# Replicating the near-tile source indices through a DRAM scratch and broadcast DMAs instead of TensorE matmuls and ScalarE copies

A Trainium2 kernel in raw Bass, reviewed for correctness before it was run.

## The reference

~~~python
import numpy as np
import jax
import jax.numpy as jnp
def _softmax(x, axis=-1):
    return jax.nn.softmax(x, axis=axis)
def _gelu(x):
    return jax.nn.gelu(x, approximate=True)
def _silu(x):
    return jax.nn.silu(x)
def _sigmoid(x):
    return jax.nn.sigmoid(x)
def _layernorm(x, axis=-1, eps=1e-05):
    m = jnp.mean(x, axis=axis, keepdims=True)
    v = jnp.var(x, axis=axis, keepdims=True)
    return (x - m) / jnp.sqrt(v + eps)
def _scatter_add(tgt, idx, src, axis=0):
    return tgt.at[idx].add(src)
def _segment_sum(src, seg, n):
    return jax.ops.segment_sum(src, seg, n)
kernel_name = 'mk_gnn_resnorm_d1_gnn_r8_422397'
def setup_inputs(seed: int=0):
    np.random.seed(seed)
    _w = jnp.asarray
    def _rec_inputs():
        import jax
        import jax.numpy as jnp
        _gk = jax.random.key(seed)
        x = -6.415e-05 + 1 * jax.random.normal(jax.random.fold_in(_gk, 1), (1250, 512), jnp.float32)
        src = jax.random.randint(jax.random.fold_in(_gk, 2), (40000,), 0, 1250, jnp.int32)
        dst = jax.random.randint(jax.random.fold_in(_gk, 3), (40000,), 0, 1250, jnp.int32)
        _o = jnp.argsort(dst, stable=True)
        src = src[_o]
        dst = dst[_o]
        edge_weight1 = -0.00598325 + 0.997157 * jax.random.normal(jax.random.fold_in(_gk, 12), (40000, 1), jnp.float32)
        return (x, src, dst, edge_weight1)
    x, src, dst, edge_weight1 = _rec_inputs()
    def _L0_gnn_setup():
        import jax, jax.numpy as jnp
        import numpy as np
        N, D, E, L = (2500, 512, 20000, 4)
        BN_EPS = 1e-05
        def _gine_layer(x, src, dst, edge_attr, eps, We, be, W1, b1, gamma, beta, W2, b2):
            e = edge_attr @ We + be
            m = jax.nn.relu(x[src] + e)
            agg = jax.ops.segment_sum(m, dst, num_segments=x.shape[0])
            h = ((1.0 + eps) * x + agg) @ W1 + b1
            mu = jnp.mean(h, axis=0)
            var = jnp.mean(jnp.square(h - mu), axis=0)
            h = (h - mu) * jax.lax.rsqrt(var + BN_EPS) * gamma + beta
            h = jax.nn.relu(h)
            return jax.nn.relu(h @ W2 + b2)
        key = jax.random.key(seed)
        ks = jax.random.split(key, 10)
        x = jax.random.normal(ks[0], (N, D), dtype=jnp.float32)
        edge_index = jax.random.randint(ks[1], (2, E), 0, N, dtype=jnp.int64)
        edge_attr = jax.random.normal(ks[2], (E, 1), dtype=jnp.float32)
        s1 = 1.0 / np.sqrt(D)
        params = {'eps': jnp.zeros((L,), jnp.float32), 'We': jax.random.normal(ks[3], (L, 1, D), jnp.float32) * 1.0, 'be': jnp.zeros((L, D), jnp.float32), 'W1': jax.random.normal(ks[4], (L, D, D), jnp.float32) * s1, 'b1': jnp.zeros((L, D), jnp.float32), 'gamma': jnp.ones((L, D), jnp.float32), 'beta': jnp.zeros((L, D), jnp.float32), 'W2': jax.random.normal(ks[5], (L, D, D), jnp.float32) * s1, 'b2': jnp.zeros((L, D), jnp.float32)}
        return {'x': x, 'edge_index': edge_index, 'edge_attr': edge_attr, **params}
    _L0_gnn_all = _L0_gnn_setup()
    _L0_gnn_in = {k: v for k, v in _L0_gnn_all.items() if k in ('eps', 'We', 'be', 'W1', 'b1', 'gamma', 'beta', 'W2', 'b2')}
    del _L0_gnn_all
    return {'x': x, 'src': src, 'dst': dst, 'edge_weight1': edge_weight1, 'L0_gnn_eps': _L0_gnn_in['eps'], 'L0_gnn_We': _L0_gnn_in['We'], 'L0_gnn_be': _L0_gnn_in['be'], 'L0_gnn_W1': _L0_gnn_in['W1'], 'L0_gnn_b1': _L0_gnn_in['b1'], 'L0_gnn_gamma': _L0_gnn_in['gamma'], 'L0_gnn_beta': _L0_gnn_in['beta'], 'L0_gnn_W2': _L0_gnn_in['W2'], 'L0_gnn_b2': _L0_gnn_in['b2']}
def reference(x, src, dst, edge_weight1, L0_gnn_eps, L0_gnn_We, L0_gnn_be, L0_gnn_W1, L0_gnn_b1, L0_gnn_gamma, L0_gnn_beta, L0_gnn_W2, L0_gnn_b2):
    import jax
    import jax.numpy as jnp
    def _L0_gnn_ref(x, edge_index, edge_attr, eps, We, be, W1, b1, gamma, beta, W2, b2):
        import jax, jax.numpy as jnp
        import numpy as np
        N, D, E, L = (2500, 512, 20000, 4)
        BN_EPS = 1e-05
        def _gine_layer(x, src, dst, edge_attr, eps, We, be, W1, b1, gamma, beta, W2, b2):
            e = edge_attr @ We + be
            m = jax.nn.relu(x[src] + e)
            agg = jax.ops.segment_sum(m, dst, num_segments=x.shape[0])
            h = ((1.0 + eps) * x + agg) @ W1 + b1
            mu = jnp.mean(h, axis=0)
            var = jnp.mean(jnp.square(h - mu), axis=0)
            h = (h - mu) * jax.lax.rsqrt(var + BN_EPS) * gamma + beta
            h = jax.nn.relu(h)
            return jax.nn.relu(h @ W2 + b2)
        src, dst = (edge_index[0], edge_index[1])
        for l in range(L):
            x = _gine_layer(x, src, dst, edge_attr, eps[l], We[l], be[l], W1[l], b1[l], gamma[l], beta[l], W2[l], b2[l])
        return x
    edge_index = jnp.stack([src, dst])
    x = _layernorm(x + _L0_gnn_ref(x, edge_index, edge_weight1, L0_gnn_eps, L0_gnn_We, L0_gnn_be, L0_gnn_W1, L0_gnn_b1, L0_gnn_gamma, L0_gnn_beta, L0_gnn_W2, L0_gnn_b2), axis=-1)
    return x
_drawn_inputs = setup_inputs
def setup_inputs(seed=0):
    import zlib
    import numpy as np
    out = dict(_drawn_inputs(seed))
    spreads = {'L0_gnn_eps': (0.0, 2.0),
     'L0_gnn_be': (0.0, 0.1),
     'L0_gnn_b1': (0.0, 2.0),
     'L0_gnn_gamma': (1.0, 0.2),
     'L0_gnn_beta': (0.0, 0.1),
     'L0_gnn_b2': (0.0, 0.1)}
    factors = {}
    for name, (base, spread) in spreads.items():
        noise = np.random.default_rng([zlib.crc32(name.encode()), seed]).standard_normal(out[name].shape)
        drawn = base * np.exp(spread * noise) if base else spread * noise
        out[name] = jnp.asarray(drawn.astype(out[name].dtype))
    for name, factor in factors.items():
        out[name] = (out[name] * factor).astype(out[name].dtype)
    return out
~~~

## The kernel before

This version passed the check below.

Parts that the change does not touch are left out, as marked.

~~~python
import itertools
import numpy as np
import concourse.bass as bass
from concourse import mybir
from contextlib import ExitStack
def gnn_layers(nc, x_pad, src_t, src_late, dst_t, w_t, We, be, W1, W2, b2, vectors, eps, out):
    fp32 = mybir.dt.float32
    bf16 = mybir.dt.bfloat16
    fp32r = mybir.dt.float32r
    i32 = mybir.dt.int32
    u8 = mybir.dt.uint8
    fp16 = mybir.dt.float16
    ALU = mybir.AluOpType
    ACT = mybir.ActivationFunctionType
    P = 128
    L, D, _ = W1.shape
    C = D // P
    N = out.shape[0]
    BLOCKS = x_pad.shape[0] // P
    T_PAD = src_t.shape[1]
    EDGES = 32 * N
    WIN, RUN, MARGIN = 32, 4, 16
    PAIR = 16
    WINDOWS = PAIR // RUN
    STEP = 2 * PAIR
    HALF = P // 2
    T = -(-EDGES // P)
    LAST = T - (BLOCKS - 1) * STEP
    assert T_PAD == BLOCKS * STEP and STEP * P == P * EDGES // N
    QUADS = STEP // 4
    EPS = 1e-05
    TAIL = N - (BLOCKS - 1) * P + MARGIN
    WARM = 4
    GAP = 2
    GUARD = 2 * P
    PLACED = HALF + 2 * MARGIN
    table = nc.dram_tensor("node_table", (N, D), fp32, kind="Internal").ap()
# ... lines 38 to 43 left out
    RUNS = list(range(0, PAIR, RUN))
    PARTS = 2
    SHORT = LAST - PAIR
    SHORT_RUNS = [-(-SHORT * g // WINDOWS) for g in range(WINDOWS)]
    FINAL = quads_of(0, RUNS, PAIR, [4] * 4) + quads_of(1, SHORT_RUNS, SHORT, [SHORT - 6, 3, 2, 1])
# ... lines 49 to 52 left out
    ROW_TILES = [13, 14, 15]
    ROW_BYTES = 4 * D
    ROW_GUARD, ROW_PIECE = 192, 32
    AT_ONCE = 4
    SORTED = range(BLOCKS - 1)
    LONG = 8
    LONG_A_STEP = STEP // LONG
    LONG_RUNS = LONG_A_STEP * len(SORTED)
    SORTED_TILES = LONG * LONG_RUNS
    NEAR_BLOCKS = [3, 4, 5, 6, 7, 8]
    RESERVED = 2
    USED = P - RESERVED
    CHOSEN = P
    EARLY_TILES = 3
    EARLY_CHOSEN = EARLY_TILES * P
    KEY_BITS, NODE_SHIFT = 17, 6
    MOVES = 10
    KINDS = 3
    FIRST_RUNS, LATER_RUNS = slice(0, LONG_A_STEP), slice(LONG_A_STEP, LONG_RUNS)
    THREE_RUNS = slice(LONG_A_STEP, LONG_RUNS, 2)
    EXTRA_RUNS = slice(2 * LONG_A_STEP + 1, LONG_RUNS, LONG_A_STEP)
    TWO_RUNS = [slice(LONG_A_STEP + 1, LONG_A_STEP + 2), slice(LONG_A_STEP + 3, LONG_RUNS, LONG_A_STEP)]
    THIRDS = (LONG_RUNS - LONG_A_STEP) // 2
    EXTRAS = list(range(LONG_RUNS)[EXTRA_RUNS])
    LANES_OF = [(0, LONG_RUNS), (LONG_RUNS, 2 * LONG_RUNS), (3 * LONG_RUNS, 3 * LONG_RUNS + THIRDS)]
    REST_LANES = (2 * LONG_RUNS, 3 * LONG_RUNS)
    EARLY_LANES = (3 * LONG_RUNS + THIRDS, 3 * LONG_RUNS + THIRDS + LONG_A_STEP)
    REST_TILES = LONG - 2
    assert EARLY_LANES[1] == P
    def kind_from(pair):
        return P * NEAR_BLOCKS[2 * pair] - MARGIN
    near_ws = nc.dram_tensor("near_ws", (P + len(EXTRAS), 2, P), fp32, kind="Internal").ap()
    LONG_WINDOWS = [0, 1, LONG, LONG + 1]
    def nears(run):
        return 3 if run in range(LONG_RUNS)[THREE_RUNS] or run in EXTRAS else 2
    IN_WINDOW = [[0, 3, 1, 2], [4, 5, 6, 7], [2, 0, 3, 1], [4, 5, 6, 7]]
    IN_FIRST = [[(2, 3, 2, 3), (0, 1, 5, 1), (5, 4, 0, 4), (6, 7, 6, 7)]] * 2
    def first_quads():
        return [[(4 * q + win, PAIR * (q // 4) + LONG * (win // 2) + IN_FIRST[q // 4][q % 4][win], win)
# ... lines 92 to 95 left out
    STEPS = [first_quads()] + [sorted_quads() for i in SORTED[1:]] + [FINAL]
# ... lines 97 to 100 left out
    NEAR_TILES = [(i, q, slot, tile) for i in SORTED for q in range(QUADS)
                  for slot, tile, _ in STEPS[i][q] if is_near(i, tile)]
    TILES_A_LAYER = len(NEAR_TILES)
    NEAR_NUMBER = {(i, tile): k for k, (i, q, slot, tile) in enumerate(NEAR_TILES)}
    def lane_of(k):
        i, _, _, tile = NEAR_TILES[k]
        run = LONG_A_STEP * i + tile // LONG
# ... lines 108 to 115 left out
    LEAD = 4
# ... lines 117 to 126 left out
    MADE = [made_at(l) for l in range(L)]
    MATCHED = [matched_at(l) for l in range(L)]
    FIRST_MATCHED = len(MATCHED[0][-1])
    ORDER = [BLOCKS - 1] + list(range(BLOCKS - 1))
    WRITTEN = [5, BLOCKS]
    EARLY_BLOCKS = ORDER[:WRITTEN[0]]
    assert sorted(EARLY_BLOCKS) == [0, 1, 2, 3, BLOCKS - 1]
    PLACES = [(part, b) for part in range(PARTS) for b in range(2)]
    IN_PARTS = [k for k, b in enumerate(ORDER) if b in NEAR_BLOCKS]
    PARTS_A_LAYER = len(IN_PARTS)
    def parts_done(k):
        return sum(m <= k for m in IN_PARTS)
    ONEHOTS = 10
    ELSEWHERE = [{tile for tile in range(STEP) if is_near(i, tile)} for i in range(BLOCKS)]
    ELSEWHERE[BLOCKS - 1] |= set(ROW_TILES)
    LANDINGS = [[[16 * sum(tile not in ELSEWHERE[i] for _, tile, _ in quad) for quad in STEPS[i]]
# ... lines 143 to 148 left out
    with ctx:
        def sb(name, shape, dt=fp32):
            return ctx.enter_context(nc.sbuf_tensor(name, shape, dt))
        def sem(name):
            return ctx.enter_context(nc.semaphore(name))
        rows = sb("rows", [P, STEP, D])
        onehot = sb("onehot", [P, 2, PAIR, WIN])
        x_now = sb("x_now", [P, BLOCKS, D])
        table_parts = sb("table_parts", [P, PARTS, len(NEAR_BLOCKS), D], fp32r)
        src_bc = sb("src_bc", [P, TILES_A_LAYER, P], u8)
        src_onehot = sb("src_onehot", [P, 2 * ONEHOTS, P], fp32r)
        hT = sb("hT", [P, C, GUARD - MARGIN + BLOCKS * P])
        W1_sb = sb("W1_sb", [P, C, D])
        late_rows = sb("late_rows", [P, len(ROW_TILES), D])
        W2_sb = rows[:, W2_SLOT:W2_SLOT + C, :]
        b2_bc = sb("b2_bc", [P, D])
# ... lines 165 to 194 left out
        lane_mask = spare(26, LONG * P).bitcast(i32)
        lanes = rows[:, 28:32, :].bitcast(i32).rearrange("p (w s) d -> p w (s d)", w=2)
        lane_ints = spare(0, 2 * REST_TILES * P).bitcast(i32).rearrange("p (v n) -> p v n", v=2)
        lane_values = spare(3, 2 * REST_TILES * P).rearrange("p (v n) -> p v n", v=2)
        We_hi = carry[:, :].bitcast(fp32r)
        We_lo = uT[:, :, :].rearrange("p c n -> p (c n)").bitcast(fp32r)
        ident_half = sb("ident_half", [P, P], fp16)
        def extra_onehot(e):
            return hT[:, 1 + e % 3, GUARD:GUARD + (LONG - 1) * P].rearrange("p (j n) -> p j n", n=P)
        src_fast = sb("src_fast", [P, T_PAD], i32)
        negw_fast = sb("negw_fast", [P, T_PAD])
        near = sb("near", [P, KINDS, LONG_RUNS, LONG], bf16)
        up_to = sb("up_to", [P, P], bf16)
        all_of = sb("all_of", [P, P], bf16)
        counts = sb("counts", [P, 2 + KINDS])
        near_src = sb("near_src", [P, P], fp16)
        near_w = sb("near_w", [P, 2, P], fp32r)
        extra_src = sb("extra_src", [P, P], fp16)
        extra_w = hT[:, 0, GUARD:GUARD + 2 * P].bitcast(fp32r).rearrange("p (v n) -> p v n", v=2)
        extra_key = sb("extra_key", [P, len(EXTRAS)], i32)
        extra_ints = sb("extra_ints", [P, 2, len(EXTRAS)], i32)
        extra_values = sb("extra_values", [P, 2, len(EXTRAS)])
        extra_edges = hT[:, 0, GUARD + 2 * P:GUARD + 2 * P + 2 * LONG * len(EXTRAS)].rearrange("p (e j v) -> p e j v", j=LONG, v=2)
        minus_place = hT[:, 0, GUARD + 3 * P:GUARD + 3 * P + LONG * len(EXTRAS)].rearrange("p (e j) -> p e j", j=LONG)
# ... lines 219 to 267 left out
        def pb(name, shape):
            return ctx.enter_context(nc.psum_tensor(name, shape, fp32))
# ... lines 270 to 314 left out
        NEAR_READY, SRC_BEGUN, MOVES_READY, WEIGHTS_READY, NEGW_BEGUN, LANES_MOVED, NEAR_W_READY, ROWS_PLACED = range(1, 9)
        BEFORE_COUNTED, KEYS_TURNED, MOVES_TURNED, WEIGHTS_TURNED = 1, 2, 4, 6
        SRC_TURNED, ROWS_TURNED, NEGW_TURNED, LAST_TURNED = range(8, 12)
        KEYS_KEPT, MOVES_KEPT, WEIGHTS_KEPT, VALUES_READY, NEAR_SRC_READY, NEAR_W_BEGUN, SRC_FAST_READY, NEGW_FAST_READY = (
# ... lines 319 to 330 left out
        extra_split = sem("extra_split")
        extra_turned = sem("extra_turned")
        extra_hi_ready = sem("extra_hi_ready")
        extra_src_ready = sem("extra_src_ready")
        extra_w_ready = sem("extra_w_ready")
        tile_ready = sem("tile_ready")
        src_spread = sem("src_spread")
        src_bc_ready = sem("src_bc_ready")
        consts_ready = sem("consts_ready")
        src_onehot_ready = sem("src_onehot_ready")
        tile_gathered = sem("tile_gathered")
        hi_ready = sem("hi_ready")
        lo_ready = sem("lo_ready")
        W2_loaded = sem("W2_loaded")
# ... lines 345 to 418 left out
        SLOW_SUMS = 8
# ... lines 420 to 424 left out
        WRITES = 16 * sum(len(real_rows(b)) for b in range(BLOCKS))
# ... lines 426 to 428 left out
            once = 16 * sum(len(real_rows(b)) for k, b in enumerate(ORDER) if group_of(k) == g)
            return times * once + (times - 1) * 16 * len(real_rows(ORDER[-1])) * (g == len(WRITTEN) - 1)
        VECTORS, ADDED = 16 * 2, 16 * 2
        def landed_count(q, l, i):
            return (sum(step[q] for layer in LANDINGS[:l] for step in layer)
                    + sum(step[q] for step in LANDINGS[l][:i + 1]))
        spread_banks = [y_ps[0], y_ps[1], pair_ps[0]]
        SPREAD = [(k, min(k + C, TILES_A_LAYER)) for k in range(0, TILES_A_LAYER, C)]
        NEAR_SPREADS = len(SPREAD)
        SPREADS = len(SPREAD)
        def fast_tiles(array):
            return array[:, 0:SORTED_TILES].rearrange("p (r j) -> p r j", j=LONG)
        def by_turn(bank, at, n):
            return bank[:, at:at + n * P].rearrange("p (j n) -> p n j", j=n)
        turned_src = by_turn(pair_ps[0], 0, 4), by_turn(y_ps[1], 0, 2)
        turned_rows = by_turn(pair_ps[1], 0, 4), by_turn(y_ps[1], 2 * P, 2)
# ... lines 445 to 461 left out
        HALVES = [slice(0, D // 2), slice(D // 2, D)]
        def y_half(h):
            return y_ps[(BLOCKS - 1 + h) % 3][:, HALVES[h]]
        GROUPS = [slice(0, 1), slice(1, 2), slice(2, C)]
        LAG = 4
        AHEAD = 3
        HR_ORDER = [(m, c) for g in GROUPS for m in range(AHEAD) for c in range(C)[g]]
        HR_ORDER += [(m, c) for m in range(AHEAD, BLOCKS) for c in range(C)]
        def hi_part(k):
            b = ORDER[k]
            if b in NEAR_BLOCKS:
                nc.scalar.copy(table_parts[0:USED, 0, b - NEAR_BLOCKS[0], :], table_stage(b)[0:USED, :]).then_inc(hi_ready, 1)
        def lo_part(k, layer):
            b = ORDER[k]
# ... lines 476 to 483 left out
        def _(sp):
            sp.dma_start(src_all[:, :], src_t).then_inc(src_loaded, 16)
            sp.dma_start(dst_all[:, :], dst_t).then_inc(dst_loaded, 16)
            sp.dma_start(w_all[:, :], w_t).then_inc(w_loaded, 16)
            sp.dma_start(be_bc[:, :], be[0:1, :].to_broadcast([P, D])).then_inc(be_loaded, 16)
            sp.dma_start(We_bc[:, :], We[0:1, :].to_broadcast([P, D])).then_inc(We_loaded, 16)
            x_blocks = x_pad.rearrange("(b p) d -> p b d", p=P)
            for k in x_order:
                sp.dma_start(x_now[:, 2 * k:2 * k + 2, :], x_blocks[:, 2 * k:2 * k + 2, :]).then_inc(x_loaded[k], 16)
            def write_block(k, part=slice(0, D)):
                for a, z, n in real_rows(ORDER[k]):
                    sp.dma_start(table[n:n + z - a, part],
                                 rows[a:z, STEP // 2 + ORDER[k], part]).then_inc(table_written[group_of(k)], 16)
            def load_vectors(l):
                sp.dma_start(eps_cur[:, :], eps[l:l + 1, :].to_broadcast([P, 1])).then_inc(vectors_loaded, 16)
                sp.dma_start(vec[:, :, :], vectors[l:l + 1, :, :, :].rearrange("o p v c -> p (o v) c")).then_inc(vectors_loaded, 16)
            def load_W1(l):
# ... lines 501 to 508 left out
            def load_w_rows(l, k):
                if k >= ONEHOTS:
                    sp.wait_ge(tile_gathered, TILES_A_LAYER * l + k + 1 - ONEHOTS)
                at = 2 * (k % ONEHOTS)
                if k >= len(w_rows):
# ... lines 514 to 518 left out
            PIECES = [(m, c, a) for m in range(len(ROW_TILES)) for c in range(C) for a in range(0, ROW_PIECE, AT_ONCE)]
# ... lines 520 to 533 left out
                    sp.dma_start(row_numbers(m)[:, c, :], src_t[ROW_PIECE * c:ROW_PIECE * (c + 1), t:t + 1].rearrange("p o -> o p"),
                                 allow_slow_non_contiguous=True).then_inc(row_numbers_loaded, 16)
            for k in range(BLOCKS):
                sp.wait_ge(staged, k + 1)
                write_block(k)
            load_W1(0)
            load_We_rows(0)
            sp.wait_ge(sort_dve, NEAR_W_READY)
            sp.dma_start(near_ws[0:P, :, :], near_w[:, :, :].bitcast(fp32)).then_inc(near_w_written, 16)
            sp.wait_ge(extra_w_ready, 1)
            sp.dma_start(near_ws[P:P + len(EXTRAS), :, :],
                         extra_w[0:len(EXTRAS), :, :].bitcast(fp32)).then_inc(near_w_written, 16)
            sp.wait_ge(near_w_written, 32)
            for k in range(ONEHOTS):
                load_w_rows(0, k)
            for l in range(L):
                sp.wait_ge(params_free, 3 * l + 3)
                for g in range(len(WRITTEN)):
                    sp.wait_ge(table_written[g], written_count(g, l + 1))
# ... lines 553 to 566 left out
                sp.wait_ge(quad_summed[6], BLOCKS * (l + 1) + 1)
                sp.dma_start(b2_bc[:, :], b2[l:l + 1, :].to_broadcast([P, D])).then_inc(added_loaded, 16)
                sp.dma_start(be_bc[:, :], be[l + 1:l + 2, :].to_broadcast([P, D])).then_inc(added_loaded, 16)
                sp.wait_ge(bn_ready, len(GROUPS) * (l + 1))
                if l == L - 1:
# ... lines 572 to 578 left out
                else:
                    sp.dma_start(We_bc[:, :], We[l + 1:l + 2, :].to_broadcast([P, D])).then_inc(We_loaded, 16)
                    load_vectors(l + 1)
                    load_W1(l + 1)
                    sp.wait_ge(tile_gathered, TILES_A_LAYER * (l + 1))
                    for k in range(BLOCKS - 1):
                        sp.wait_ge(staged, BLOCKS * (l + 1) + k + 1)
# ... lines 586 to 599 left out
        def _(pool):
# ... lines 601 to 626 left out
            def gather_early(l):
# ... lines 628 to 633 left out
                else:
                    pool.wait_ge(sort_act, NEGW_FAST_READY)
                    pool.wait_ge(sort_dve, NEAR_W_READY)
                for q in range(QUADS):
# ... lines 638 to 661 left out
        def _(act):
            def keep_consts():
                nc.scalar.copy(cols_ps, cols[:, 0:P])
                nc.scalar.copy(node_in_ps, node_in[:, :]).then_inc(consts_ready, 1)
            act.wait_ge(iotas, 1)
            keep_consts()
            act.wait_ge(We_loaded, 16)
            nc.scalar.copy(We_ps[:, :], We_bc[:, :]).then_inc(We_ready, 1)
            def keep_spread(m):
                act.wait_ge(src_spread, m + 1)
                k, z = SPREAD[m]
                nc.scalar.copy(src_bc[:, k:z, :].rearrange("q b p -> q (b p)"),
                               spread_banks[m % 3][:, 0:(z - k) * P]).then_inc(src_bc_ready, 1)
            act.wait_ge(sort_dve, WEIGHTS_READY)
            negw_runs = fast_tiles(negw_all)
            all_runs = slice(0, LONG_RUNS)
            nc.scalar.copy(lane_runs(weights, (0, 3 * LONG_RUNS), 3), of_runs(negw_runs, all_runs, 3))
            nc.scalar.copy(lane_runs(weights, LANES_OF[2]), of_runs(negw_runs, THREE_RUNS))
            nc.scalar.copy(lane_runs(weights, EARLY_LANES), of_runs(negw_runs, FIRST_RUNS)).then_inc(sort_act, 1)
            def keep_lanes(to, banks, turned_at):
                for h, bank in enumerate(banks):
                    act.wait_ge(sort_pe, turned_at + h)
                    nc.scalar.copy(to[:, h * D:(h + 1) * D], bank[:, :]).then_inc(sort_act, 1)
            keep_lanes(lane_keys, pair_ps, KEYS_TURNED)
            keep_lanes(lane_moves, y_ps[0:2], MOVES_TURNED)
            keep_lanes(lanes[:, 1, :].bitcast(fp32), pair_ps, WEIGHTS_TURNED)
            nc.scalar.copy(We_hi[0:1, :], We_bc[0:1, :]).then_inc(We_hi_ready, 1)
            def make_extra_onehot(e):
                if e == 0:
# ... lines 691 to 700 left out
            for k in range(BLOCKS):
# ... lines 702 to 704 left out
                hi_part(k)
            act.wait_ge(extra_summed, len(EXTRAS))
            nc.scalar.copy(extra_key[:, :], extra_ps[:, :, 0])
            nc.scalar.copy(extra_values[:, 1, :], extra_ps[:, :, 1]).then_inc(extra_kept, 1)
            act.wait_ge(sort_dve, LANES_MOVED)
            nc.scalar.copy(lane_values, lane_ints).then_inc(sort_act, 1)
            nc.scalar.activation(near_src[:, :], lane_ints[:, 0, 0:P], ACT.Identity,
                                 bias=minus_from[:, 0:1]).then_inc(sort_act, 1)
            nc.scalar.mul(near_w[:, 0, :], lanes[:, 1, 0:P].bitcast(fp32), -0.5).then_inc(sort_act, 1)
            act.wait_ge(extra_turned, 1)
            nc.scalar.mul(extra_w[0:len(EXTRAS), 0, :], extra_turned_ps[0:len(EXTRAS), 1, :], -0.5).then_inc(extra_hi_ready, 1)
            act.wait_ge(sort_pe, LAST_TURNED)
            for array, turned in ((src_fast, turned_src), (negw_fast, turned_w)):
                for runs, tiles, values in placings(turned):
                    last = nc.scalar.copy(fast_tiles(array)[:, runs, tiles], values)
                last.then_inc(sort_act, 1)
            act.wait_ge(cleared, 1)
            for m in range(SPREADS):
                keep_spread(m)
            for loaded in x_loaded:
                act.wait_ge(loaded, 16)
            def copy_w(b):
                act.wait_ge(w_summed[0], b + 2)
                act.wait_ge(w_summed[1], b + 2)
                for h in range(2):
                    nc.scalar.mul(pair_w[:, h, :], w_ps[:, 3 * h:3 * h + 3], -1.0).then_inc(w_copied, 1)
            def next_w(b):
                act.wait_ge(w_copied, 2 * b)
                nc.scalar.copy(pair_w[:, 2, :], pair_w[:, 1, :]).then_inc(w_shifted, 1)
                act.wait_ge(w_shifted, b)
                copy_w(b)
# ... lines 736 to 744 left out
            def copy_pair(h, n, summed, value):
                act.wait_ge(block_summed, n + 1)
                act.wait_ge(summed, value)
                nc.scalar.copy(pair_sb[:, h, :], pair_ps[h][:, :]).then_inc(pair_copied[h], 1)
            def make_tiles(l, place):
                for k in MADE[l].get(place, []):
                    i, q, slot, _ = NEAR_TILES[k]
                    if k == 0:
# ... lines 753 to 755 left out
                        act.wait_ge(y_summed, BLOCKS * l)
                    act.wait_ge(tile_gathered, TILES_A_LAYER * l + k + 1)
                    act.wait_ge(quad_summed[q], BLOCKS * l + i + 1)
                    nc.scalar.activation(rows[:, slot, :], y_ps[k % 2][:, :], ACT.Relu).then_inc(tile_ready, 1)
            def finish_block(n):
                act.wait_ge(block_summed, n + 2)
                act.wait_ge(h_summed, n + 1)
                nc.scalar.copy(uT[:, :, :], uT_ps[:, :, :]).then_inc(uT_copied, 1)
            def finish_h(n, i):
                act.wait_ge(h_summed, n + 2)
# ... lines 766 to 837 left out
            def dense(l):
# ... lines 839 to 858 left out
                def prepare_layer():
                    act.wait_ge(We_loaded, 16 * (l + 2))
                    nc.scalar.copy(We_ps[:, :], We_bc[:, :]).then_inc(We_ready, 1)
                    nc.scalar.copy(We_hi[0:1, :], We_bc[0:1, :]).then_inc(We_hi_ready, 1)
                relu_places = [0] + list(range(AHEAD, BLOCKS))
                if l == L - 1:
# ... lines 865 to 906 left out
        def _(dve):
# ... lines 908 to 918 left out
                                                             h_copied, slow_done, x_updated]:
                dve.sem_inc(s, 1)
            dve.wait_ge(src_loaded, 16)
            dve.wait_ge(iotas, 1)
            sorted_src = fast_tiles(src_all)
            nc.vector.tensor_scalar(up_to[:, :], cols[:, 0:P], part[:, 0:1], None, ALU.is_ge)
            nc.vector.tensor_scalar(ident_half[:, :], cols[:, 0:P], part[:, 0:1], None, ALU.is_equal)
            nc.vector.tensor_scalar(ident[:, :], cols[:, 0:P], part[:, 0:1], None, ALU.is_equal)
            then_wait(nc.vector.tensor_scalar(within[:, :], src_all[:, 0:SORTED_TILES], float(MARGIN), None, ALU.add))
            nc.vector.memset(near[:, :, :, :], 0.0)
            then_wait(nc.vector.tensor_scalar(within[:, :], within[:, :], P - 1, None, ALU.bitwise_and))
            within_runs = within[:, :].rearrange("p (r j) -> p r j", j=LONG)
            then_wait(nc.vector.tensor_scalar(chosen_any[:, :, :], within_runs, float(USED), None, ALU.is_lt))
            def match(c, runs, tiles, pair):
                some = near_from[:, runs, tiles]
# ... lines 934 to 946 left out
            nc.vector.scalar_tensor_tensor(near[:, 2, FIRST_RUNS, :], sorted_src[:, FIRST_RUNS, :], float(P * 4 - MARGIN),
                                           early_from, ALU.is_lt, ALU.add).then_inc(sort_dve, 1)
            then_wait(nc.vector.tensor_scalar(minus_from[:, :], part[:, :], float(LONG_A_STEP), None, ALU.is_lt))
            for low, op in ((LANES_OF[1][0], ALU.is_ge), (LANES_OF[1][0], ALU.is_ge),
                            (LANES_OF[1][0] + LONG_A_STEP, ALU.is_lt), (LANES_OF[2][0], ALU.is_ge)):
                then_wait(nc.vector.scalar_tensor_tensor(minus_from[:, :], part[:, :], float(low), minus_from[:, :], op, ALU.add))
            then_wait(nc.vector.tensor_scalar(minus_from[:, :], minus_from[:, :], float(-2 * P), float(2 * P - kind_from(0)),
                                              ALU.mult, ALU.add))
# ... lines 955 to 993 left out
            PARTED = [(0, all_runs, CHOSEN), (1, all_runs, CHOSEN), (2, LATER_RUNS, CHOSEN), (2, FIRST_RUNS, EARLY_CHOSEN)]
# ... lines 995 to 1030 left out
                return nc.vector.tensor_tensor(
                    to, cols_ps[:, 0:WIN].unsqueeze(1).to_broadcast([P, tiles, WIN]),
                    local_all[:, at:at + tiles].unsqueeze(2).to_broadcast([P, tiles, WIN]), ALU.is_equal)
            def make_src_onehot(l, k):
                if k >= ONEHOTS:
                    dve.wait_ge(tile_gathered, TILES_A_LAYER * l + k + 1 - ONEHOTS)
                at = 2 * (k % ONEHOTS)
                nodes = node_in_ps if k >= FIRST_MATCHED else node_in[:, :]
                nc.vector.tensor_tensor(
                    src_onehot[0:USED, at:at + 2, :], nodes[0:USED, :].unsqueeze(2).to_broadcast([USED, 2, P]),
                    src_bc[0:USED, k:k + 1, :].to_broadcast([USED, 2, P]), ALU.is_equal).then_inc(src_onehot_ready, 1)
            def make_place(i):
                nc.vector.tensor_scalar(place0(i, P), cols_ps, target[:, 2 * i:2 * i + 1], None, ALU.is_equal)
                nc.vector.tensor_scalar(place1(i, 0, PLACED), cols_ps[:, 0:PLACED], target[:, 2 * i + 1:2 * i + 2], None,
                                        ALU.is_equal).then_inc(place_ready, 1)
            dve.wait_ge(w_loaded, 16)
            then_wait(nc.vector.tensor_scalar(negw_all[:, :], w_all[:, :], -1.0, None, ALU.mult))
# ... lines 1048 to 1055 left out
            then_wait(last)
            then_wait(nc.vector.tensor_reduce(sound[:, :], ok[:, :], mybir.AxisListType.X, ALU.min))
            nc.vector.tensor_scalar(flag[:, :], sound[0:1, 0:1], 0.0, None, ALU.is_equal).then_inc(flag_ready, 1)
            nc.vector.tensor_scalar(mask_lo[:, :], node[:, :], 0.0, None, ALU.is_ge)
            windows = [slice(WIN * g, WIN * (g + 1)) for g in range(WINDOWS)]
# ... lines 1061 to 1085 left out
            def move_lanes(k):
# ... lines 1087 to 1090 left out
                then_wait(nc.vector.copy_predicated(
                    lanes[:, :, 0:end], lane_mask[:, 0:end].unsqueeze(1).to_broadcast([P, 2, end]),
                    lanes[:, :, shift:shift + end]))
            dve.wait_ge(sort_act, WEIGHTS_KEPT + 1)
            then_wait(nc.vector.scalar_tensor_tensor(lanes[:, 0, :], lane_moves[:, :], KEY_BITS, lane_keys[:, :],
                                                     ALU.logical_shift_left, ALU.bitwise_or))
# ... lines 1097 to 1114 left out
            nc.vector.tensor_copy(extra_values[:, 0, :], extra_ints[:, 0, :]).then_inc(extra_split, 1)
            dve.wait_ge(sort_act, NEAR_W_BEGUN)
            nc.vector.scalar_tensor_tensor(near_w[:, 1, :], lanes[:, 1, 0:P].bitcast(fp32), -0.5,
                                           near_w[:, 0, :], ALU.mult, ALU.subtract).then_inc(sort_dve, 1)
            dve.wait_ge(extra_hi_ready, 1)
            nc.vector.tensor_scalar(extra_src[0:len(EXTRAS), :], extra_turned_ps[0:len(EXTRAS), 0, :], float(-kind_from(2)), None,
                                    ALU.add).then_inc(extra_src_ready, 1)
            nc.vector.scalar_tensor_tensor(extra_w[0:len(EXTRAS), 1, :], extra_turned_ps[0:len(EXTRAS), 1, :], -0.5,
                                           extra_w[0:len(EXTRAS), 0, :], ALU.mult, ALU.subtract).then_inc(extra_w_ready, 1)
            dve.wait_ge(We_hi_ready, 1)
            nc.vector.tensor_tensor(We_lo[0:1, :], We_bc[0:1, :], We_hi[0:1, :], ALU.subtract).then_inc(We_parts_ready, 1)
# ... lines 1126 to 1244 left out
            def layer_begins(l):
                dve.wait_ge(x_updated, BLOCKS * l + 1)
                dve.wait_ge(We_ready, l + 1)
                dve.wait_ge(consts_ready, l + 1)
            def edges(l):
                if l == 0:
                    dve.wait_ge(src_bc_ready, SPREADS)
                    for k in MATCHED[l][-1]:
                        make_src_onehot(l, k)
                    dve.wait_ge(sort_act, NEGW_FAST_READY)
                    w_onehots(0)
                make_place(0)
                for i in range(BLOCKS):
# ... lines 1258 to 1275 left out
                            bn_scales(l, g)
                    mean_and_variance(l, c)
                bn_scales(l, len(GROUPS) - 1)
            def slow_edges(l):
                sums = rows[:, SLOW_SUMS:SLOW_SUMS + BLOCKS, :]
                if l == 0:
                    dve.wait_ge(src_bc_ready, SPREADS)
                    for k in MATCHED[l][-1]:
                        make_src_onehot(l, k)
                dve.sem_inc(tile_gathered, TILES_A_LAYER)
                dve.wait_ge(lo_ready, PARTS_A_LAYER * (l + 1))
                for q in (0, 1, 2, 6, 7):
                    dve.sem_inc(quad_summed[q], BLOCKS)
# ... lines 1289 to 1293 left out
                with dve.Fori(0, T) as t:
# ... lines 1295 to 1301 left out
                    for b in range(BLOCKS):
                        m = BLOCKS * (T * l + t) + b
                        dve.wait_ge(slow_chain, k0 + 2 + b)
                        nc.vector.tensor_scalar(onehot_block, cols[:, 0:P], float(P * b), row_one[:, 0:1],
                                                ALU.add, ALU.is_equal).then_inc(slow_onehot, 1)
                        dve.wait_ge(slow_summed, m + 1)
                        nc.vector.tensor_tensor(sums[:, b, :], sums[:, b, :], y_ps[0][:, :],
# ... lines 1309 to 1327 left out
            def dense(l):
                dve.wait_ge(added_loaded, ADDED * (l + 1))
                def add_b2(k, b):
                    dve.wait_ge(y_summed, BLOCKS * l + k + 1)
                    nc.vector.tensor_tensor(y_stage(b), y_ps[k % 3][:, :], b2_bc[:, :], ALU.add).then_inc(y_added, 1)
                    dve.wait_ge(y_added, BLOCKS * l + k + 1)
                def add_b2_half(b, h):
# ... lines 1335 to 1400 left out
        def _(pe):
# ... lines 1402 to 1408 left out
            pe.wait_ge(row_ready, 1)
            nc.tensor.matmul(base_ps, ones[0:1, :], row_all[0:1, :], start=True, stop=True).then_inc(base_spread, 1)
            pe.wait_ge(bad_counted, 1)
            nc.tensor.matmul(bad_ps, ones[:, :], counts[:, :], start=True, stop=True).then_inc(bad_summed, 1)
            def lanes_at(array):
                return lambda j: array[:, j, :]
# ... lines 1415 to 1422 left out
            turn_lanes(y_ps[0:2], lanes_at(moves))
            pe.wait_ge(sort_act, KEYS_KEPT + 1)
            turn_lanes(pair_ps, lanes_at(weights))
            def turn_values(bank, array, a, z):
# ... lines 1427 to 1429 left out
                last.then_inc(sort_pe, 1)
            pe.wait_ge(sort_act, MOVES_KEPT + 1)
            for e in range(len(EXTRAS)):
                pe.wait_ge(extra_onehot_ready, e + 1)
# ... lines 1434 to 1442 left out
            last.then_inc(extra_turned, 1)
            pe.wait_ge(sort_act, VALUES_READY)
            for bank, array in zip((pair_ps[0], pair_ps[1], y_ps[0]), values):
                turn_values(bank, array, 0, 4)
            for bank, at, array in zip((y_ps[1], y_ps[1], turned_uT), (0, 2 * P, 0), values):
                for j in range(2):
                    last = nc.tensor.matmul(bank[:, at + j * P:at + (j + 1) * P], array[:, (4 + j) * P:(5 + j) * P],
                                            ident[:, :], start=True, stop=True, is_transpose=True)
            last.then_inc(sort_pe, 1)
            pe.wait_ge(sort_dve, ROWS_PLACED)
            pe.wait_ge(sort_act, NEGW_FAST_READY)
            pe.wait_ge(extra_src_ready, 1)
            def spread_src(m):
                if m >= 3:
                    pe.wait_ge(src_bc_ready, m - 2)
                for k in range(*SPREAD[m]):
                    at = (k - SPREAD[m][0]) * P
                    lane = lane_of(k)
                    if lane < P:
                        last = nc.tensor.matmul(spread_banks[m % 3][:, at:at + P],
                                                ident_half[:, lane:lane + 1].to_broadcast([P, P]),
                                                near_src[:, :], start=True, stop=True)
                    else:
                        last = nc.tensor.matmul(spread_banks[m % 3][:, at:at + P],
                                                ident_half[0:len(EXTRAS), lane - P:lane - P + 1].to_broadcast([len(EXTRAS), P]),
                                                extra_src[0:len(EXTRAS), :], start=True, stop=True)
                last.then_inc(src_spread, 1)
            for m in range(SPREADS):
                spread_src(m)
            def sum_w(b):
                if b:
                    pe.wait_ge(w_sum_ready, b)
                    pe.wait_ge(w_copied, 2 * b)
                    pe.wait_ge(h_copied, b)
                for h in range(2):
# ... lines 1478 to 1496 left out
            def sum_quad(q, l, i):
# ... lines 1498 to 1500 left out
                if any(is_near(i, tile) for _, tile, _ in quad):
                    pe.wait_ge(tile_ready, TILES_A_LAYER * l + near_through(i, q))
                for t in quad:
                    slot, tile, win = t
# ... lines 1505 to 1535 left out
            def gather_tiles(l, place):
                for k in MADE[l].get(place, []):
                    pe.wait_ge(src_onehot_ready, TILES_A_LAYER * l + k + 1)
                    pe.wait_ge(w_rows[k % len(w_rows)], w_rows_count(l, k))
                    if k == 0:
# ... lines 1541 to 1544 left out
                    if k > 1:
                        pe.wait_ge(tile_ready, TILES_A_LAYER * l + k - 1)
                    for part, b in PLACES:
                        last = nc.tensor.matmul(y_ps[k % 2][:, :], src_onehot[:, 2 * (k % ONEHOTS) + b, :],
# ... lines 1549 to 1589 left out
            def product_last(n, l, i):
                pe.wait_ge(half_uT_copied, l + 1)
                pe.wait_ge(W1_loaded, 16 * (l + 1))
                pe.wait_ge(h_copied, n + 1)
                pe.wait_ge(w_sum_ready, min(i + 2, BLOCKS))
                for c, first, end in ((0, 0, 2), (1, 0, 2), (0, 2, C), (1, 2, C), (2, 0, C), (3, 0, C)):
                    if (c, first) == (0, 2):
# ... lines 1597 to 1602 left out
            def product_h(n, l, i=None):
# ... lines 1604 to 1606 left out
                if i is not None:
                    pe.wait_ge(w_sum_ready, min(i + 2, BLOCKS))
                for c in range(C):
                    for k in range(C):
# ... lines 1611 to 1613 left out
            def idle_products(to, times):
                for _ in range(times):
                    nc.tensor.matmul(to, src_onehot[:, 0, :], table_parts[:, 0, 0, :], start=True, stop=True)
            pe.wait_ge(flag_ready, 1)
            slow = pe.value_load(flag[0:1, 0:1], min_val=0, max_val=1)
            def edges(l):
                if l == 0:
                    pe.wait_ge(src_bc_ready, SPREADS)
                gather_tiles(l, -1)
                for i in range(BLOCKS):
                    edge_step(l, i)
                idle_products(y_ps[1 - TILES_A_LAYER % 2][:, :], GAP)
                close_last(BLOCKS * l + i, l, i)
                product_last(BLOCKS * l + i, l, i)
# ... lines 1628 to 1669 left out
def kernel(**inputs):
    import concourse.bacc as bacc
    from concourse.bass_utils import run_bass_kernel_spmd
    P, STEP, MARGIN = 128, 32, 16
    x = np.asarray(inputs["x"])
    N, D = x.shape
# ... lines 1676 to 1686 left out
    L = W1.shape[0]
# ... lines 1688 to 1702 left out
    args = [nc.dram_tensor(name, a.shape, mybir.dt.from_np(a.dtype), kind="ExternalInput").ap()
            for name, a in arrays.items()]
    out = nc.dram_tensor("out", (N, D), mybir.dt.float32, kind="ExternalOutput").ap()
# ... lines 1706 to 1709 left out
~~~

## The change

The change fills `src_bc`, the per-partition copy of each near tile's source indices, by DMA. `near_src` and `extra_src` become uint8, are written to a small DRAM scratch `near_srcs`, and are read back with a partition broadcast in two groups, so that most of the lanes of the first two steps arrive early. TensorE and ScalarE lose the spreading matmuls and PSUM copies, and `ident_half` goes away. VectorE waits, in layer 0 only, for the group that holds the tile it is about to match.

~~~diff
--- before.py
+++ after.py
@@ -81,8 +81,13 @@
     assert EARLY_LANES[1] == P
     def kind_from(pair):
         return P * NEAR_BLOCKS[2 * pair] - MARGIN
     near_ws = nc.dram_tensor("near_ws", (P + len(EXTRAS), 2, P), fp32, kind="Internal").ap()
+    near_srcs = nc.dram_tensor("near_srcs", (P + len(EXTRAS), P), u8, kind="Internal").ap()
+    SOON = 2 * LONG_A_STEP
+    SPREAD = ([(a, a + SOON) for a, _ in LANES_OF[0:2]],
+              [(a + SOON, z) for a, z in LANES_OF[0:2]] + [LANES_OF[2], (P, P + len(EXTRAS))])
+    SPREAD_AT = {lane: at for at, lane in enumerate(lane for group in SPREAD for a, z in group for lane in range(a, z))}
     LONG_WINDOWS = [0, 1, LONG, LONG + 1]
     def nears(run):
         return 3 if run in range(LONG_RUNS)[THREE_RUNS] or run in EXTRAS else 2
     IN_WINDOW = [[0, 3, 1, 2], [4, 5, 6, 7], [2, 0, 3, 1], [4, 5, 6, 7]]
@@ -154,9 +159,9 @@
         rows = sb("rows", [P, STEP, D])
         onehot = sb("onehot", [P, 2, PAIR, WIN])
         x_now = sb("x_now", [P, BLOCKS, D])
         table_parts = sb("table_parts", [P, PARTS, len(NEAR_BLOCKS), D], fp32r)
-        src_bc = sb("src_bc", [P, TILES_A_LAYER, P], u8)
+        src_bc = sb("src_bc", [P, len(SPREAD_AT), P], u8)
         src_onehot = sb("src_onehot", [P, 2 * ONEHOTS, P], fp32r)
         hT = sb("hT", [P, C, GUARD - MARGIN + BLOCKS * P])
         W1_sb = sb("W1_sb", [P, C, D])
         late_rows = sb("late_rows", [P, len(ROW_TILES), D])
@@ -197,20 +202,19 @@
         lane_ints = spare(0, 2 * REST_TILES * P).bitcast(i32).rearrange("p (v n) -> p v n", v=2)
         lane_values = spare(3, 2 * REST_TILES * P).rearrange("p (v n) -> p v n", v=2)
         We_hi = carry[:, :].bitcast(fp32r)
         We_lo = uT[:, :, :].rearrange("p c n -> p (c n)").bitcast(fp32r)
-        ident_half = sb("ident_half", [P, P], fp16)
         def extra_onehot(e):
             return hT[:, 1 + e % 3, GUARD:GUARD + (LONG - 1) * P].rearrange("p (j n) -> p j n", n=P)
         src_fast = sb("src_fast", [P, T_PAD], i32)
         negw_fast = sb("negw_fast", [P, T_PAD])
         near = sb("near", [P, KINDS, LONG_RUNS, LONG], bf16)
         up_to = sb("up_to", [P, P], bf16)
         all_of = sb("all_of", [P, P], bf16)
         counts = sb("counts", [P, 2 + KINDS])
-        near_src = sb("near_src", [P, P], fp16)
+        near_src = sb("near_src", [P, P], u8)
         near_w = sb("near_w", [P, 2, P], fp32r)
-        extra_src = sb("extra_src", [P, P], fp16)
+        extra_src = sb("extra_src", [P, P], u8)
         extra_w = hT[:, 0, GUARD:GUARD + 2 * P].bitcast(fp32r).rearrange("p (v n) -> p v n", v=2)
         extra_key = sb("extra_key", [P, len(EXTRAS)], i32)
         extra_ints = sb("extra_ints", [P, 2, len(EXTRAS)], i32)
         extra_values = sb("extra_values", [P, 2, len(EXTRAS)])
@@ -333,10 +337,10 @@
         extra_hi_ready = sem("extra_hi_ready")
         extra_src_ready = sem("extra_src_ready")
         extra_w_ready = sem("extra_w_ready")
         tile_ready = sem("tile_ready")
-        src_spread = sem("src_spread")
-        src_bc_ready = sem("src_bc_ready")
+        near_src_written = sem("near_src_written")
+        src_spread = [sem(f"src_spread{g}") for g in range(len(SPREAD))]
         consts_ready = sem("consts_ready")
         src_onehot_ready = sem("src_onehot_ready")
         tile_gathered = sem("tile_gathered")
         hi_ready = sem("hi_ready")
@@ -431,12 +435,12 @@
         VECTORS, ADDED = 16 * 2, 16 * 2
         def landed_count(q, l, i):
             return (sum(step[q] for layer in LANDINGS[:l] for step in layer)
                     + sum(step[q] for step in LANDINGS[l][:i + 1]))
-        spread_banks = [y_ps[0], y_ps[1], pair_ps[0]]
-        SPREAD = [(k, min(k + C, TILES_A_LAYER)) for k in range(0, TILES_A_LAYER, C)]
-        NEAR_SPREADS = len(SPREAD)
-        SPREADS = len(SPREAD)
+        def spread_place(k):
+            return SPREAD_AT[lane_of(k)]
+        def spread_group(k):
+            return next(g for g, group in enumerate(SPREAD) if any(a <= lane_of(k) < z for a, z in group))
         def fast_tiles(array):
             return array[:, 0:SORTED_TILES].rearrange("p (r j) -> p r j", j=LONG)
         def by_turn(bank, at, n):
             return bank[:, at:at + n * P].rearrange("p (j n) -> p n j", j=n)
@@ -536,14 +540,28 @@
             for k in range(BLOCKS):
                 sp.wait_ge(staged, k + 1)
                 write_block(k)
             load_W1(0)
+            def spread_src(g):
+                for a, z in SPREAD[g]:
+                    at = SPREAD_AT[a]
+                    sp.dma_start(src_bc[0:USED, at:at + z - a, :].rearrange("q b p -> q (b p)"),
+                                 near_srcs[a:z, :].rearrange("(o b) p -> o (b p)", o=1).to_broadcast(
+                                     [USED, (z - a) * P])).then_inc(src_spread[g], 16)
+            sp.wait_ge(sort_act, NEAR_SRC_READY)
+            sp.dma_start(near_srcs[0:P, :], near_src[:, :]).then_inc(near_src_written, 16)
+            sp.wait_ge(near_src_written, 16)
+            spread_src(0)
             load_We_rows(0)
+            sp.wait_ge(extra_src_ready, 1)
+            sp.dma_start(near_srcs[P:P + len(EXTRAS), :], extra_src[0:len(EXTRAS), :]).then_inc(near_src_written, 16)
             sp.wait_ge(sort_dve, NEAR_W_READY)
             sp.dma_start(near_ws[0:P, :, :], near_w[:, :, :].bitcast(fp32)).then_inc(near_w_written, 16)
             sp.wait_ge(extra_w_ready, 1)
             sp.dma_start(near_ws[P:P + len(EXTRAS), :, :],
                          extra_w[0:len(EXTRAS), :, :].bitcast(fp32)).then_inc(near_w_written, 16)
+            sp.wait_ge(near_src_written, 32)
+            spread_src(1)
             sp.wait_ge(near_w_written, 32)
             for k in range(ONEHOTS):
                 load_w_rows(0, k)
             for l in range(L):
@@ -666,13 +684,8 @@
             act.wait_ge(iotas, 1)
             keep_consts()
             act.wait_ge(We_loaded, 16)
             nc.scalar.copy(We_ps[:, :], We_bc[:, :]).then_inc(We_ready, 1)
-            def keep_spread(m):
-                act.wait_ge(src_spread, m + 1)
-                k, z = SPREAD[m]
-                nc.scalar.copy(src_bc[:, k:z, :].rearrange("q b p -> q (b p)"),
-                               spread_banks[m % 3][:, 0:(z - k) * P]).then_inc(src_bc_ready, 1)
             act.wait_ge(sort_dve, WEIGHTS_READY)
             negw_runs = fast_tiles(negw_all)
             all_runs = slice(0, LONG_RUNS)
             nc.scalar.copy(lane_runs(weights, (0, 3 * LONG_RUNS), 3), of_runs(negw_runs, all_runs, 3))
@@ -718,10 +731,8 @@
                 for runs, tiles, values in placings(turned):
                     last = nc.scalar.copy(fast_tiles(array)[:, runs, tiles], values)
                 last.then_inc(sort_act, 1)
             act.wait_ge(cleared, 1)
-            for m in range(SPREADS):
-                keep_spread(m)
             for loaded in x_loaded:
                 act.wait_ge(loaded, 16)
             def copy_w(b):
                 act.wait_ge(w_summed[0], b + 2)
@@ -921,9 +932,8 @@
             dve.wait_ge(src_loaded, 16)
             dve.wait_ge(iotas, 1)
             sorted_src = fast_tiles(src_all)
             nc.vector.tensor_scalar(up_to[:, :], cols[:, 0:P], part[:, 0:1], None, ALU.is_ge)
-            nc.vector.tensor_scalar(ident_half[:, :], cols[:, 0:P], part[:, 0:1], None, ALU.is_equal)
             nc.vector.tensor_scalar(ident[:, :], cols[:, 0:P], part[:, 0:1], None, ALU.is_equal)
             then_wait(nc.vector.tensor_scalar(within[:, :], src_all[:, 0:SORTED_TILES], float(MARGIN), None, ALU.add))
             nc.vector.memset(near[:, :, :, :], 0.0)
             then_wait(nc.vector.tensor_scalar(within[:, :], within[:, :], P - 1, None, ALU.bitwise_and))
@@ -1033,13 +1043,16 @@
                     local_all[:, at:at + tiles].unsqueeze(2).to_broadcast([P, tiles, WIN]), ALU.is_equal)
             def make_src_onehot(l, k):
                 if k >= ONEHOTS:
                     dve.wait_ge(tile_gathered, TILES_A_LAYER * l + k + 1 - ONEHOTS)
+                if l == 0:
+                    g = spread_group(k)
+                    dve.wait_ge(src_spread[g], 16 * len(SPREAD[g]))
                 at = 2 * (k % ONEHOTS)
                 nodes = node_in_ps if k >= FIRST_MATCHED else node_in[:, :]
                 nc.vector.tensor_tensor(
                     src_onehot[0:USED, at:at + 2, :], nodes[0:USED, :].unsqueeze(2).to_broadcast([USED, 2, P]),
-                    src_bc[0:USED, k:k + 1, :].to_broadcast([USED, 2, P]), ALU.is_equal).then_inc(src_onehot_ready, 1)
+                    src_bc[0:USED, spread_place(k):spread_place(k) + 1, :].to_broadcast([USED, 2, P]), ALU.is_equal).then_inc(src_onehot_ready, 1)
             def make_place(i):
                 nc.vector.tensor_scalar(place0(i, P), cols_ps, target[:, 2 * i:2 * i + 1], None, ALU.is_equal)
                 nc.vector.tensor_scalar(place1(i, 0, PLACED), cols_ps[:, 0:PLACED], target[:, 2 * i + 1:2 * i + 2], None,
                                         ALU.is_equal).then_inc(place_ready, 1)
@@ -1247,9 +1260,8 @@
                 dve.wait_ge(We_ready, l + 1)
                 dve.wait_ge(consts_ready, l + 1)
             def edges(l):
                 if l == 0:
-                    dve.wait_ge(src_bc_ready, SPREADS)
                     for k in MATCHED[l][-1]:
                         make_src_onehot(l, k)
                     dve.wait_ge(sort_act, NEGW_FAST_READY)
                     w_onehots(0)
@@ -1278,9 +1290,8 @@
                 bn_scales(l, len(GROUPS) - 1)
             def slow_edges(l):
                 sums = rows[:, SLOW_SUMS:SLOW_SUMS + BLOCKS, :]
                 if l == 0:
-                    dve.wait_ge(src_bc_ready, SPREADS)
                     for k in MATCHED[l][-1]:
                         make_src_onehot(l, k)
                 dve.sem_inc(tile_gathered, TILES_A_LAYER)
                 dve.wait_ge(lo_ready, PARTS_A_LAYER * (l + 1))
@@ -1450,26 +1461,8 @@
                                             ident[:, :], start=True, stop=True, is_transpose=True)
             last.then_inc(sort_pe, 1)
             pe.wait_ge(sort_dve, ROWS_PLACED)
             pe.wait_ge(sort_act, NEGW_FAST_READY)
-            pe.wait_ge(extra_src_ready, 1)
-            def spread_src(m):
-                if m >= 3:
-                    pe.wait_ge(src_bc_ready, m - 2)
-                for k in range(*SPREAD[m]):
-                    at = (k - SPREAD[m][0]) * P
-                    lane = lane_of(k)
-                    if lane < P:
-                        last = nc.tensor.matmul(spread_banks[m % 3][:, at:at + P],
-                                                ident_half[:, lane:lane + 1].to_broadcast([P, P]),
-                                                near_src[:, :], start=True, stop=True)
-                    else:
-                        last = nc.tensor.matmul(spread_banks[m % 3][:, at:at + P],
-                                                ident_half[0:len(EXTRAS), lane - P:lane - P + 1].to_broadcast([len(EXTRAS), P]),
-                                                extra_src[0:len(EXTRAS), :], start=True, stop=True)
-                last.then_inc(src_spread, 1)
-            for m in range(SPREADS):
-                spread_src(m)
             def sum_w(b):
                 if b:
                     pe.wait_ge(w_sum_ready, b)
                     pe.wait_ge(w_copied, 2 * b)
@@ -1616,10 +1609,8 @@
                     nc.tensor.matmul(to, src_onehot[:, 0, :], table_parts[:, 0, 0, :], start=True, stop=True)
             pe.wait_ge(flag_ready, 1)
             slow = pe.value_load(flag[0:1, 0:1], min_val=0, max_val=1)
             def edges(l):
-                if l == 0:
-                    pe.wait_ge(src_bc_ready, SPREADS)
                 gather_tiles(l, -1)
                 for i in range(BLOCKS):
                     edge_step(l, i)
                 idle_products(y_ps[1 - TILES_A_LAYER % 2][:, :], GAP)
~~~

## The check

The check is the build for the chip, then a run in the instruction-level simulator with its race detector on. The run must end, and the outputs must be finite and agree with the reference within bounds. The ways it can end:

A. it passes
B. a data race: two accesses to the same memory (SBUF, PSUM or DRAM) that nothing orders, a PSUM bank conflict among them
C. a semaphore race: a wait that different increments can meet, or an increment or clear that is not ordered with a wait and can change what the wait sees
D. deadlock or hang: instructions wait on each other for ever, whether the build finds the cycle, the simulator stops, or the run times out
E. NaN or inf turns up in an output or on the way
F. wrong values: finite, but they differ from the reference by more than the check allows
G. a read of memory that was never written or still holds another tile's data, or an access out of bounds
H. the build refuses the kernel: no space, an operand or instruction that the hardware rules do not allow, or a check of the builder such as low-precision accumulation
I. the chip stops the program with an error

## The review, before the run

**Lane map.** `LONG_RUNS` is 36, `THIRDS` is 16 and `len(EXTRAS)` is 7.
- Group 0 is lanes 0–7 and 36–43. Group 1 is 8–35, 44–71, 108–123 and 128–134.
- That makes 16 + 79 = 95 places. `nears` gives 36·2 + 16 + 7 = 95 near tiles, so `src_bc` keeps its size.
- Rest lanes 72–107 and early lanes 124–127 are not near lanes. A lane outside the map would be an error while building. Part of `lane_of` is not shown, but the counts agree.

**Layout.** The old matmul put row `lane` of `near_src` on every partition. The new DMA puts `near_srcs[a + b, p]` at `src_bc[q, at + b, p]`, and `spread_place(k)` selects the same row. The last piece is places 88–94 from DRAM rows 128–134, in bounds. Only partitions `0:USED` are filled, and `make_src_onehot` reads only `0:USED`.

**dtype.** Near values are `src - kind_from`, within 0–255, and the old path also ended in u8. Rest and early lanes now also go through the u8 cast with values such as −624. They reach `near_srcs` but are never spread, so their rounding or saturation is irrelevant.

**`near_src` to DRAM.** ScalarE's `sort_act` increments run 1 for the weights, 2–7 for `keep_lanes`, 8 for the values, 9 for `near_src`, 10 for `near_w`, then 11 and 12. The increment sits on the activation itself, and SP waits `NEAR_SRC_READY`. That constant's value is not shown, but the order of the names fits 9.

**DRAM write before read.**
- SP waits 16 on `near_src_written` before `spread_src(0)`. The second write is issued after that wait, and SP waits 32 before `spread_src(1)`.
- `extra_src[0:7]` is covered by `extra_src_ready`.
- Neither SBUF source is rewritten in the code shown.

**`src_bc` before VectorE.** The groups have 2 and 4 DMAs, and the waits are `16 * len(SPREAD[g])`, 32 and 64. These are full totals on separate semaphores, as the Trainium skill's DMA page demands. Layer 0 matches all 95 tiles and so waits for both groups; later layers need no wait.

**Deadlock.** VectorE now depends on SP.
- In the lines shown, SP needs `staged`, `sort_act` 9, `extra_src_ready`, `NEAR_W_READY` and `extra_w_ready`. All but `staged`, whose producer is not shown, visibly come before VectorE's `edges(0)`, and none needs `src_bc`.
- `load_We_rows(0)` now follows the wait for 9. Its inputs `We_hi` and `We_lo` are made around the same stage, and `We_lo` follows VectorE's wait for 10. No cycle is visible.

**PSUM.** The spread banks are no longer used for this.
- TensorE keeps `pe.wait_ge(sort_dve, ROWS_PLACED)` and `pe.wait_ge(sort_act, NEGW_FAST_READY)`. These cover the reads of the turned values in `pair_ps` and `y_ps`.
- VectorE reads `extra_turned_ps` for `extra_src` and `extra_w` after `NEAR_W_READY`, and `ROWS_PLACED` is the next `sort_dve` value. The dropped TensorE wait on `extra_src_ready` is therefore implied.
- VectorE's early matches use SBUF `node_in`. `make_place(0)`, which reads `cols_ps`, still follows the wait for `NEGW_FAST_READY`.

**Least trusted place.** The old `src_bc_ready` also put VectorE and TensorE behind ScalarE's `act.wait_ge(cleared, 1)`. That transitive edge is gone. If either engine touched cleared memory without another signal, this would be a race. The cleared buffers are not shown. ScalarE still waits before its own edge work, and its own `w_copied` and `pair_copied` signals to TensorE come after that wait. A second hidden risk is scratch aliased onto `src_bc`, which is now written earlier; the visible scratch views lie in `rows`, `hT`, `carry` and `uT`.

**Build.** The broadcast form matches `be[0:1, :].to_broadcast`. SBUF use falls with `ident_half` gone and the u8 tiles, and one semaphore is added.

Chances: A 0.80, B 0.06, C 0.01, D 0.04, E 0.01, F 0.03, G 0.02, H 0.03, I 0.00.

Forecast: A

## The result

The version passed the check. It also gave the right result on a Trainium2 chip.

## Why

No run with a part left out is shown. The version passed the build, the simulator with its race detector, and a chip run. The code gives these reasons.

**DRAM write before broadcast read.** SP issues the write of `near_srcs[0:P, :]`, then `sp.wait_ge(near_src_written, 16)`, then `spread_src(0)`. The write of the extra rows is issued after that wait. `sp.wait_ge(near_src_written, 32)` therefore stands for both complete writes before `spread_src(1)`. Without the first wait, the broadcast could read rows that had not landed. The DMA page of the Trainium skill says that sharing a queue does not order two such DMAs. That slip was not run.

**Broadcast before match.** Group 0 has 2 DMAs and group 1 has 4. `dve.wait_ge(src_spread[g], 16 * len(SPREAD[g]))` thus waits for 32 and 64, which are the whole totals. SP issues group 1 without waiting for group 0 to land, so the two groups can be in flight together. A single shared semaphore with a wait for 32 could have been met by increments of group 1. The list `src_spread`, one semaphore per group, removes that. That slip was not run either.

**The map.** `SPREAD[0]` covers lanes 0–7 and 36–43, which is 16 places. `SPREAD[1]` covers 28 + 28 + 16 + 7 = 79. The writer uses `SPREAD_AT[a]` as the start of each range, and the reader uses `SPREAD_AT[lane_of(k)]`. Both come from one dictionary built by walking the same ranges, so they cannot disagree. Had the reader kept `k:k + 1`, tiles would have taken the wrong lanes.

**The dtype.** `minus_from` works out as −256·m − 112, where m counts the comparisons that hold.
- Lanes 0–3 get −624, lanes 4–35 get −368 and lanes 36–39 get −880.
- Lanes 40–71 get −624 and lanes 108–123 get −880.

These are minus `kind_from` of pairs 1, 0, 2, 1 and 2. Each pair of blocks spans 256 nodes, so a near value fits u8. The old path also ended in a u8 copy. Rest lanes 72–107 and early lanes 124–127 may leave the range, but no range in `SPREAD` names them.

**PSUM after the old matmuls.** TensorE keeps `pe.wait_ge(sort_dve, ROWS_PLACED)` and `pe.wait_ge(sort_act, NEGW_FAST_READY)`. Two reader groups of the turned banks signal through these. The removed `pe.wait_ge(extra_src_ready, 1)` is implied. VectorE increments it after reaching `NEAR_W_READY` (7) and before `ROWS_PLACED` (8). TensorE's gathers still wait for `src_onehot_ready`, which `make_src_onehot` raises in layer 0 after its `src_spread` wait.

**No cycle.** In SP's code the wait for `NEAR_SRC_READY` comes first, then those for `extra_src_ready`, `NEAR_W_READY` and `extra_w_ready`. In VectorE's code the producers of the last three come before `edges(0)` or `slow_edges(0)`, where it first waits on `src_spread`. ScalarE produces the first, and nothing printed before it depends on `src_bc`. The run ended, which agrees.

**Not settled.** Most of `lane_of`, the bodies of `made_at` and `matched_at`, and what raises `cleared`, are left out. The pass shows that the race detector found no fault from the lost ordering through `act.wait_ge(cleared, 1)` on the path taken. The result does not say whether `edges` or `slow_edges` ran. Whichever did not is untested by this run.

## On a chip

A simulator pass leaves open how the DMA engines interleave on silicon; the Trainium skill's DMA page says semaphore increments can arrive engine by engine before all data has landed, and the waits here ask for full totals. The chip run also gave the right result, but one good run does not cover every timing. Nothing shown says how ScalarE casts the out-of-range values of the unused lanes to u8.

## The review in hindsight

The forecast was right. What decided it was working the waits out with numbers: "The groups have 2 and 4 DMAs, and the waits are `16 * len(SPREAD[g])`, 32 and 64. These are full totals on separate semaphores". Counting the lanes to 16 + 79 = 95 supported the layout, though part of `lane_of` is not printed. Tracing `ROWS_PLACED` after `extra_src_ready` closed the removed TensorE wait.

The review named the lost order behind `cleared` as the place of least trust. That was a fair doubt which the printed code could not close, and the run's race detector raised nothing there.

One point is thinner than it looks. "Layer 0 matches all 95 tiles and so waits for both groups" holds for the fast path only. The printed lines of `slow_edges` match just `MATCHED[l][-1]` in layer 0, and the review did not treat that path separately.

## What to carry to other kernels

When a copy made by compute engines is replaced by a write to DRAM and a broadcast read, check that the read is issued only after the write's full semaphore count. Check also that each group of DMAs in flight has its own semaphore, waited to its whole total. List every wait that the removed code carried, and find for each one whose order the remaining code still needs a surviving signal that implies it, because such waits may have ordered more than the data they named. Where a layout changes, check that writer and reader take their place from the same map.
